# A change to a kernel

A Trainium2 kernel in raw Bass. Each change is traced through the code before it is run; then its result is given, and at the end why.

## The inputs

From the reference program:

~~~python
kernel_name = 'mk_decoder_preln_d1_seqx_r4_30eed7'
~~~

The reference program's inputs, by name, type and shape:

~~~text
x: float32 [8, 256, 256]
ctx_1024: float32 [8, 256, 256]
L0_attn_w1: float32 [256, 256]
L0_attn_w2: float32 [256, 256]
L0_attn_w3: float32 [256, 256]
L0_attn_conv_w: float32 [256, 1, 3]
L0_attn_conv_b: float32 [256]
L0_attn_A_w: float32 [512, 256]
L0_attn_A_b: float32 [512]
L0_attn_B_w: float32 [512, 256]
L0_attn_B_b: float32 [512]
L0_attn_C_w: float32 [256, 512]
L0_attn_C_b: float32 [256]
L0_attn_D_w: float32 [256, 256]
L0_attn_D_b: float32 [256]
L0_attn_dl_w: float32 [512, 256]
L0_attn_dl_b: float32 [512]
L0_xattn_WQ: float32 [256, 256]
L0_xattn_bQ: float32 [256]
L0_xattn_WK: float32 [256, 256]
L0_xattn_bK: float32 [256]
L0_xattn_WV: float32 [256, 256]
L0_xattn_bV: float32 [256]
L0_xattn_WO: float32 [256, 256]
L0_xattn_bO: float32 [256]
L0_ffn_router_w: float32 [8, 256]
L0_ffn_w1: float32 [8, 256, 1024]
L0_ffn_w2: float32 [8, 1024, 256]
~~~

## The kernel

This version passes the check below. Parts that the changes do not touch are left out, as marked.

~~~python
from contextlib import ExitStack
import concourse.bass as bass
from concourse import mybir
F32 = mybir.dt.float32
F32R = mybir.dt.float32r
BF16 = mybir.dt.bfloat16
F16 = mybir.dt.float16
U32 = mybir.dt.uint32
ALU = mybir.AluOpType
ACT = mybir.ActivationFunctionType
AX = mybir.AxisListType
P = 128
B, L, D = 8, 256, 256
N = B * L
DC = D // P
NT = N // P
BLK = 512
TPB = BLK // P
NBLK = N // BLK
HID = 512
HC = HID // P
HEADS, HD = 16, 16
SCALE = 1.0 / HD ** 0.5
E, K, FF = 8, 2, 1024
FC = FF // P
CAP = int(1.25 * N * K / E) + 1
ST = 6
SP_ = -(-CAP // (ST * 4)) * 4
# ... lines 29 to 34 left out
VP = 2 * HD
MIX = {}
# ... lines 37 to 52 left out
def memory(ctx, nc, prefix):
    def sb(name, shape, dt=F32):
        return ctx.enter_context(nc.sbuf_tensor(f"{prefix}_{name}", shape, dt))
    def pb(name, shape, dt=F32):
        return ctx.enter_context(nc.psum_tensor(f"{prefix}_{name}", shape, dt))
    return sb, pb
def ge(eng, sem, value):
    if value > 0:
        eng.wait_ge(sem, value)
class Chain:
    def __init__(self, eng, sem):
        self.eng, self.sem, self.n = eng, sem, 0
    def step(self, ins):
        self.n += 1
        ins.then_inc(self.sem, 1)
    def settled(self):
        self.eng.wait_ge(self.sem, self.n)
# ... lines 70 to 87 left out
    sb, _ = memory(ctx, nc, "c")
# ... lines 89 to 99 left out
def other_constants(pool, S, c):
# ... lines 101 to 113 left out
    for e in range(2):
        pool.affine_select(out=c["later"][:, e, :, :], in_=c["later"][:, e, :, :], compare_op=ALU.is_ge, fill=NEG,
                           base=P // 2 * e, pattern=[[-P // 2, 2], [1, P]], channel_multiplier=-1).then_inc(S["constant"], 1)
        pool.affine_select(out=c["laterT"][:, e, :, :], in_=c["laterT"][:, e, :, :], compare_op=ALU.is_ge, fill=NEG,
                           base=-P // 2 * e, pattern=[[P // 2, 2], [-1, P]], channel_multiplier=1).then_inc(S["constant"], 1)
    pool.affine_select(out=c["before"][:, :], in_=c["before"][:, :], compare_op=ALU.is_ge,
                       fill=0.0, base=-1, pattern=[[1, P]], channel_multiplier=-1).then_inc(S["constant"], 1)
RING = {"dl": (0, 2, 5, 8), "A": (1, 3, 6, 9), "B": (4, 7, 10, 11)}
HIGH_ORDER = ("w1", "dl_w", "A_w", "B_w", "D_w", "WQ", "w2")
# ... lines 123 to 129 stand in the diff
class Lead:
    def __init__(self, nc, ctx):
        sb, pb = memory(ctx, nc, "l")
        self.hi, self.lo = sb("hi", [P, AREA], F32R), sb("lo", [P, AREA], F32R)
        self.qkh, self.qkl = sb("qkh", [P, DC, BLK], F32R), sb("qkl", [P, DC, BLK], F32R)
# ... lines 135 to 142 left out
def lay(sp, A, M, lead, qd, kd, g):
    b, k = divmod(g, 2)
    ge(sp, A["st"], 3 * (g - ITEMS + 1))
    if g < ITEMS:
        sp.wait_ge(A["minus"], g + 1)
    if b % 2 == 0:
        sp.wait_ge(M["q_st"], 96 * (b // 2 + 1))
        sp.wait_ge(M["k_st"], 96 * (b // 2 + 1))
    for m, src in ((lead.q3[g % ITEMS], qd), (lead.k3[g % ITEMS], kd)):
        rows = src.rearrange("(k e s r p) n -> k e (s r) p n", k=DC, e=2, s=3, r=HD)
        for e in range(2):
            sp.dma_start(m[64 * e:64 * e + 3 * HD, :, :].bitcast(F32), rows[k, e][:, :, b * L:(b + 1) * L])\
                .then_inc(A[f"laid{g % ITEMS}"], 16)
# ... lines 156 to 161 left out
        at = 64 * e + 3 * HD
        sp.dma_start(lead.q3[g % ITEMS][at:at + 2, :, :].bitcast(F32),
                     md.rearrange("(g n e p) t -> g e n p t", n=2, e=2, p=4)[g, e]).then_inc(A[f"m_in{g % 2}"], 16)
def load_values(sp, A, M, lead, vd, b):
    ge(sp, A["pv"], 6 * (b - 1))
    if b < 2:
        sp.wait_ge(M["C"], DC * NBLK)
    if b % 2 == 0:
        sp.wait_ge(M["v_st"], 16 * (b // 2 + 1))
    sp.dma_start(lead.v32[b % 2].bitcast(F32), vd[b * L:(b + 1) * L, :].rearrange("(t p) v -> p t v", p=P))\
        .then_inc(A[f"v_in{b % 2}"], 16)
# ... lines 173 to 195 left out
        at = e * 4 * P + (p if s == 0 else p % 2) * keys
        mm = pe.matmul(lead.sbank[:, at:at + keys], q[rows, p, tok], kx[rows, p, 0:keys], start=False,
                       stop=True, skip_group_check=True)
    mm.then_inc(A["s"], 1)
def maxima(dve, A, lead, u):
    g, s = divmod(u, 3)
    dve.wait_ge(A["s"], u + 1)
    nm = lead.nm[g % 2]
    if s == 0:
        src, dst = lead.sbank[:, :].rearrange("q (e p k) -> q e p k", e=2, p=4), nm[:, :, :, 0]
    else:
        src, dst = lead.sbank[:, :].rearrange("q (e p k) -> q e p k", e=2, p=2), nm[:, :, 2 * s - 2:2 * s, 1]
    dve.tensor_reduce(dst, src, AX.X, ALU.max).then_inc(A["nm"], 1)
def turn_maxima(dve, A, own, lead, g):
    dve.wait_ge(A["nm"], 3 * g + 3)
    ge(dve, A["mx"], g)
    mx, flat = lead.mx, lead.nm[g % 2][:, :, :, :].rearrange("q e p t -> q (e p t)")
    own.step(dve.tensor_copy(mx[:, 0, :], flat))
    own.settled()
    own.step(dve.tensor_tensor(mx[:, 1, :], flat, mx[:, 0, :].bitcast(F32), ALU.subtract))
    own.settled()
    ge(dve, A["md"], 16 * (g - 1))
    dve.transpose(lead.mt[g % 2][:, :], mx[:, :, :].rearrange("q n c -> q (n c)").bitcast(F32)).then_inc(A["mx"], 1)
def mixer_and_projections(nc, sems, c, lead, x_sb, bo, a, disp, qd, kd, vd, md):
    with ExitStack() as ctx:
        sb, pb = memory(ctx, nc, "m")
        S, A = sems["m"], sems["a"]
        wh, wl = sb("wh", [P, WO_AT - AREA], F32R), sb("wl", [P, WO_AT - AREA], F32R)
        qkh, qkl = lead.qkh, lead.qkl
# ... lines 225 to 231 left out
        ve2, rstd2 = sb("ve2", [P, NT]), sb("rstd2", [P, NT])
# ... lines 233 to 249 left out
        def weights(name, k, m0, m):
            at, _, out = MIX[name]
            s = slice(at + k * out + m0, at + k * out + m0 + m)
            return high_part(s), low_part(s)
# ... lines 254 to 281 left out
        with nc.Block() as block:
            @block.sync
            def _(sp):
# ... lines 285 to 326 left out
                for dst, src in ((bq, a["L0_xattn_bQ"]), (bk, a["L0_xattn_bK"]), (bv[:, 0:D], a["L0_xattn_bV"].to_broadcast([P, D])),
                                 (bv[:, D:2 * D], a["L0_xattn_bV"].to_broadcast([P, D])),
                                 (bo, a["L0_xattn_bO"].to_broadcast([P, D]))):
                    sp.dma_start(dst[:, :], src).then_inc(S["in_rest"], 16)
                for i in range(NBLK + 1):
# ... lines 332 to 338 left out
                    if i == 1:
                        sp.wait_ge(S["blank"], 1)
                        for n in range(E):
                            sp.dma_start(disp[n * SLOTS:(n + 1) * SLOTS, :].rearrange("(p t) d -> p t d", t=ST),
# ... lines 343 to 351 stand in the diff
                load_maxima(sp, A, lead, md, 0)
# ... lines 353 to 356 left out
            def _(pool):
                def low_weights(names):
                    first, last = columns(names[0]).start, columns(names[-1]).stop
# ... lines 360 to 363 left out
                def power(n, ve, rstd, s):
                    pool.wait_ge(S["ve"], n)
                    pool.tensor_tensor(rstd[:, s], ve[:, s], c["mhalf"][:, s], ALU.pow).then_inc(S["rstd"], 1)
# ... lines 367 to 370 left out
                def low(name, out, src, high, high_sem, n, count):
                    pool.wait_ge(S[high_sem], count)
                    pool.tensor_tensor(out[:, n, :], src, high[:, n, :].bitcast(F32), ALU.subtract).then_inc(S[name], 1)
# ... lines 374 to 386 left out
                for i in range(NBLK + 2):
                    now, last = i < NBLK, 0 <= i - 1 < NBLK
# ... lines 389 to 407 left out
                        g_low(i, 2)
                        g_low(i, 3)
# ... lines 410 to 423 stand in the diff
            def _(act):
                def high_weights(names, sem):
                    first, last = columns(names[0]).start, columns(names[-1]).stop
                    act.wait_ge(S[sem[0]], sem[1])
                    act.activation(high_part(slice(first, last)), stage[:, first:last], ACT.Copy).then_inc(S["wh"], 1)
                def normed(i):
                    act.wait_ge(S["off1"], 1 if i == 1 else 2)
                    ge(act, S["xT"], DC * i)
                    ge(act, S["qT"], DC * (i - 2))
                    for t in range(TPB):
                        n = TPB * i + t
                        act.activation(xn[:, t, :], tile(n), ACT.Identity, bias=off1[:, n:n + 1], scale=rstd1[:, n:n + 1])\
                            .then_inc(S["xn"], 1)
                def x_high(i):
                    for k in range(DC):
                        act.wait_ge(S["xT"], DC * i + k + 1)
                        ge(act, S["v"], 2 * (i - 1))
                        act.activation(xbh[:, k, :], pair(i - 1, "T", k)[:, :], ACT.Copy).then_inc(S["xh"], 1)
                def before_conv(i, m):
                    act.wait_ge(S["w1"], DC * i + m + 1)
                    ge(act, S["conv"], DC * i)
                    ge(act, S["sl"], DC * i)
                    src = pair(i - 1, "W1", m)[:, :]
# ... lines 447 to 598 left out
            def _(pe):
# ... lines 600 to 650 left out
                def w2(i):
# ... lines 652 to 657 left out
                    for m in range(DC):
                        split_product(pe, pair(i + 1, "W2", m)[:, :], products("w2", m, (xah, xal))).then_inc(S["w2"], 1)
                def w3(i):
                    if i == 0:
                        pe.wait_ge(S["identr"], 1)
                    pe.wait_ge(S["zh"], DC * (i + 1))
# ... lines 664 to 670 stand in the diff
                            parts = []
                            for k in range(DC):
                                (h, l) = weights("w3", k, 0, D)
                                parts += [(zh[:, k, tok], h), (zh[:, k, tok], l), (zl[:, k, tok], h)]
                            for q, (lhs, rhs) in enumerate(parts[:-1]):
# ... lines 676 to 680 left out
                            mm = pe.matmul(out, *parts[-1], start=False, stop=True, skip_group_check=True)
                        mm.then_inc(S["w3"], 1)
# ... lines 683 to 689 left out
                def values(i):
                    ge(pe, S["x_out"], 2 * i)
                    pe.wait_ge(S["dx"], DC * (i + 1))
                    for n in range(2):
                        for j in range(2):
                            tok = slice((2 * n + j) * P, (2 * n + j + 1) * P)
                            mm = split_product(pe, pair(i, "V", n)[:, j * D:(j + 1) * D],
                                               [((xbh[:, k, tok], xbl[:, k, tok]), weights("WV", k, 0, D)) for k in range(DC)])
                        mm.then_inc(S["v"], 1)
                def queries(i):
                    pe.wait_ge(S["xh2"], DC * (i + 1))
                    pe.wait_ge(S["xl2"], DC * (i + 1))
# ... lines 702 to 708 stand in the diff
                        pe.wait_ge(S["ring"], 12 * NBLK)
                    mask(pe, A, c, lead, u)
                    scores(pe, A, lead, u)
                turn_x(0)
                w1(0)
                for i in range(NBLK + 2):
                    now, last = i < NBLK, 0 <= i - 1 < NBLK
                    if now:
                        chunk(i, "dl", 0)
# ... lines 718 to 725 stand in the diff
                    if i + 1 < NBLK:
# ... lines 727 to 732 left out
                    if i + 1 < NBLK:
                        w1(i + 1)
# ... lines 735 to 741 stand in the diff
                        chunk(i, "A", 3)
                        turn_c(i)
                        chunk(i, "B", 2)
                        chunk(i, "B", 3)
# ... lines 746 to 752 stand in the diff
                        mixed(i, 0)
# ... lines 754 to 763 stand in the diff
                def low_weights(first, last):
                    high_done(dve, first)
                    s = slice(columns(first).start, columns(last).stop)
                    dve.tensor_tensor(low_part(s), stage[:, s], high_part(s).bitcast(F32), ALU.subtract).then_inc(S["wlv"], 1)
                def first_normed():
                    dve.wait_ge(S["rstd"], 1)
                    for t in range(TPB):
                        dve.tensor_scalar(xn[:, t, :], tile(t), mom1[:, 0, t:t + 1], rstd1[:, t:t + 1],
                                          ALU.subtract, ALU.mult).then_inc(S["xn"], 1)
# ... lines 773 to 775 left out
                def statistics(st, mom, ve, n0, n1):
                    for n in range(n0, n1):
                        own.step(dve.bn_stats(st[:, n, :], tile(n)))
                    own.settled()
                    variance_and_mean(dve, own, S["ve"], st, mom, ve, slice(n0, n1))
                def offset(n, s):
                    dve.wait_ge(S["rstd"], n)
                    dve.scalar_tensor_tensor(off1[:, s], mom1[:, 0, s], -1.0, rstd1[:, s], ALU.mult, ALU.mult).then_inc(S["off1"], 1)
                def low(name, out, src, high, sem, n, count):
                    dve.wait_ge(S[sem], count)
                    dve.tensor_tensor(out[:, n, :], src, high[:, n, :].bitcast(F32), ALU.subtract).then_inc(S[name], 1)
# ... lines 787 to 819 left out
                    dve.scalar_tensor_tensor(e[:, n % 2, :], ring("A", m)[:, :], Ab[:, m:m + 1], e[:, n % 2, :],
                                             ALU.add, ALU.mult).then_inc(S["ring"], 1)
# ... lines 822 to 842 left out
                def summed(i, m):
# ... lines 844 to 848 left out
                    for b in range(2):
                        s = slice(b * L, (b + 1) * L)
                        src = pair(i, "C", m)[:, s]
# ... lines 852 to 857 left out
                def normed(i):
                    dve.wait_ge(S["rstd"], i + 4)
                    dve.wait_ge(S["xT"], DC * upto(i + 3))
                    for t in range(TPB):
                        n = TPB * i + t
                        dve.tensor_scalar(xn[:, t, :], tile(n), mom2[:, 0, n:n + 1], rstd2[:, n:n + 1],
                                          ALU.subtract, ALU.mult).then_inc(S["xn2"], 1)
                def biased_low(i, name, bias, period):
                    if i == 0:
# ... lines 867 to 874 stand in the diff
                            .then_inc(S[name.lower() + "l"], 1)
                def value(i, n):
# ... lines 877 to 880 left out
                    for s in range(2):
                        ins = dve.tensor_tensor(v_rows(n, s), v_heads(pair(i, "V", n), s), v_heads(bv, s), ALU.add)
# ... lines 883 to 890 left out
                dve.tensor_scalar(cw[:, :, :], cw[:, :, :], 0.5, None, ALU.mult).then_inc(S["half"], 1)
                dve.tensor_scalar(cb[:, :], cb[:, :], 0.5, None, ALU.mult).then_inc(S["half"], 1)
# ... lines 893 to 908 left out
                dve.tensor_scalar(stage[:, columns("w2")], stage[:, columns("w2")], 0.5, None, ALU.mult).then_inc(S["half"], 1)
                offset(2, slice(TPB, 2 * TPB))
                for i in range(NBLK + 2):
                    now, last = i < NBLK, 0 <= i - 1 < NBLK
# ... lines 913 to 927 left out
                    if i == 0:
                        dve.wait_ge(S["x2"], 16 * (NBLK - 2))
                        statistics(st1, mom1, ve1, 2 * TPB, NT)
                    if now:
                        delta(i, 2)
# ... lines 933 to 940 stand in the diff
                        gate(i - 1, 0)
                    if i + 1 < NBLK:
                        conv(i + 1, 1)
                    if last:
# ... lines 945 to 950 left out
                    if last and not now:
# ... lines 952 to 958 stand in the diff
                        silu(i + 1, 0)
                        silu(i + 1, 1)
                    if i == 0:
                        offset(3, slice(2 * TPB, NT))
# ... lines 963 to 967 left out
                        weighted(i, 3)
# ... lines 969 to 981 stand in the diff
                        normed(i - 1)
# ... lines 983 to 987 left out
                        last_sum(i, 0)
# ... lines 989 to 1000 stand in the diff
    HU = 2 * FC
    TU = 2 * DC
    FG = E * FC
# ... lines 1004 to 1010 stand in the diff
        A, S, R, F, M = sems["a"], sems["w"], sems["r"], sems["f"], sems["m"]
        q3, k3, v32 = lead.q3, lead.k3, lead.v32
        x3 = sb("x3", [P, NT, XW])
        rw, wo = sb("rw", [P, DC, E]), sb("wo", [P, DC, D])
        st, mom = sb("st", [P, TPB, 6]), sb("mom", [P, 4, TPB])
        ve, rstd, off = sb("ve", [P, TPB]), sb("rstd", [P, TPB]), sb("off", [P, TPB])
        xt = sb("xt", [P, DC, BLK])
# ... lines 1018 to 1025 left out
        s1 = [sb(f"s1_{n}", [P, W1]) for n in range(2)]
        s2 = [sb(f"s2_{n}", [P, W2]) for n in range(2)]
        w1h, w1l = sb("w1h", [P, W1], F32R), sb("w1l", [P, W1], F32R)
        w2h, w2l = sb("w2h", [P, W2], F32R), sb("w2l", [P, W2], F32R)
        with ExitStack() as early:
            sba, pba = memory(early, nc, "a")
            pr = [sba(f"pr{n}", [P, 8 * P]) for n in range(3)]
# ... lines 1033 to 1040 stand in the diff
        xh = [lead.hi[:, n * xw:(n + 1) * xw].rearrange("p (k s) -> p k s", k=DC) for n in range(2)]
        xl = [lead.lo[:, n * xw:(n + 1) * xw].rearrange("p (k s) -> p k s", k=DC) for n in range(2)]
# ... lines 1043 to 1051 left out
        def w1_piece(m, f):
            return m[:, :].rearrange("p (k f) -> p k f", k=DC)[:, :, f * P:(f + 1) * P]
        def w2_piece(m, f):
# ... lines 1055 to 1075 stand in the diff
                                 w1[e * D:(e + 1) * D, :].rearrange("(k p) f -> p k f", p=P)).then_inc(F[f"s1_{e % 2}"], 16)
                    ge(sp, F["w2l"], FC * (e - 1))
                    sp.dma_start(s2[e % 2][:, :].rearrange("p (k d) -> p k d", k=FC),
                                 w2[e * FF:(e + 1) * FF, :].rearrange("(k p) d -> p k d", p=P)).then_inc(F[f"s2_{e % 2}"], 16)
# ... lines 1080 to 1084 left out
                def store_base(i):
                    sp.wait_ge(S["base"], i + 1)
                    sp.dma_start(out[i * BLK:(i + 1) * BLK, :].rearrange("(t p) d -> p t d", p=P),
# ... lines 1088 to 1109 stand in the diff
                    if g % 4 == 0 and g >= 8:
                        store_base(g // 4 - 2)
# ... lines 1112 to 1120 left out
            def _(pool):
                def with_bias(i):
                    m = x_sb[:, i * TPB * D:(i + 1) * TPB * D].rearrange("p (t d) -> p t d", d=D)
                    pool.tensor_tensor(m, m, bo[:, :].unsqueeze(1).to_broadcast([P, TPB, D]), ALU.add).then_inc(S["xb"], 1)
                def power(i):
                    pool.wait_ge(S["ve"], i + 1)
                    pool.tensor_tensor(rstd[:, :], ve[:, :], c["mhalf"][:, 0:TPB], ALU.pow).then_inc(S["rstd"], 1)
                def base(i):
# ... lines 1129 to 1134 stand in the diff
                    if n == 0:
                        pool.wait_ge(S["tok"], 1)
# ... lines 1137 to 1142 left out
                def low_w1(e, f):
                    pool.wait_ge(F["w1h"], FC * e + f + 1)
# ... lines 1145 to 1151 left out
                def give(e, t):
# ... lines 1153 to 1159 left out
                    pool.indirect_dma_start(
                        out=out, out_offset=bass.IndirectOffsetOnAxis(ap=to[:, e % 3, t:t + 1], axis=0),
                        in_=y[e % 2][:, t, :], in_offset=None, bounds_check=N + SLOTS - 1, oob_is_err=True,
                        compute_op=ALU.add).then_inc(F["added"], 16)
                pool.iota(x3[:, :, TOK:TOK + 1].bitcast(U32), [[P, NT], [1, 1]], base=0, channel_multiplier=1)\
                    .then_inc(S["tok"], 1)
# ... lines 1166 to 1175 stand in the diff
                        if due(t, SEND + n) is not None:
                            scatter(due(t, SEND + n), n)
# ... lines 1178 to 1191 left out
            def _(act):
# ... lines 1193 to 1196 left out
                def normed(i, j):
                    act.wait_ge(S["off"], i + 1)
                    for t in (2 * j, 2 * j + 1):
                        act.activation(x3[:, TPB * i + t, 0:D], tile(x_sb, TPB * i + t), ACT.Identity,
                                       bias=off[:, t:t + 1], scale=rstd[:, t:t + 1]).then_inc(S["x3"], 1)
# ... lines 1202 to 1215 stand in the diff
                    f, k = divmod(n, DC)
                    act.wait_ge(F["T"], TU * e + n + 1)
                    ge(act, F["h"], HU * (e - 1))
                    act.activation(xh[e % 2][:, k, half(f)], tb[n % 2][:, 0:HALF], ACT.Copy).then_inc(F["xh"], 1)
# ... lines 1220 to 1223 left out
                def high(n):
# ... lines 1225 to 1227 left out
                    act.activation(hh[:, g % 3, half(u)], v[:, n % 4, :], ACT.Copy).then_inc(F["hh"], 1)
                def result(e, t):
                    if t < 2:
                        act.wait_ge(F["y"], 2 * e + 1)
                    else:
                        act.wait_ge(F["r"], FC * (e + 1))
                    act.wait_ge(F["ws"], e + 1)
                    ge(act, F["added"], 16 * ST * (e - 1))
                    act.activation(y[e % 2][:, t, :], eb[t // 2][0:SP_, (t % 2) * D:(t % 2 + 1) * D], ACT.Copy,
                                   scale=ws[:, e % 2, t:t + 1]).then_inc(F["y_act"], 1)
                for t in range(END):
# ... lines 1239 to 1251 stand in the diff
                    turned(0, n)
# ... lines 1253 to 1272 left out
            def _(pe):
# ... lines 1274 to 1278 left out
                def turned(n):
# ... lines 1280 to 1283 left out
                    for p, e in heads(g, s):
# ... lines 1285 to 1288 left out
                        at = e * 4 * P + (p if s == 2 else p % 2) * w
                        mm = pe.matmul(tbank[:, at:at + w], kx[rows, p, key], q[rows, p, tok], start=False, stop=True,
                                       skip_group_check=True)
                    mm.then_inc(A["st"], 1)
                def weigh(n):
                    g, s = divmod(n, 3)
# ... lines 1295 to 1301 stand in the diff
                        for j in range(4):
                            jj, e = divmod(j, 2)
# ... lines 1304 to 1310 stand in the diff
                def project(b):
# ... lines 1312 to 1321 stand in the diff
                            mm = pe.matmul(bank0[:, t * D:(t + 1) * D], ot[:, k, at:at + P], wo[:, k, :],
                                           start=k == 0, stop=k == DC - 1)
# ... lines 1324 to 1336 stand in the diff
                    pe.wait_ge(S["xt"], 2 * (i + 1))
                    ge(pe, R["i8"], TPB * i)
                    ge(pe, R["tmp"], i)
                    for t in range(TPB):
                        for k in range(DC):
                            mm = pe.matmul(lb[:, t * E:(t + 1) * E], xt[:, k, t * P:(t + 1) * P], rw[:, k, :],
                                           start=k == 0, stop=k == DC - 1)
                    mm.then_inc(S["lg"], 1)
                def ranks(i):
                    pe.wait_ge(R["both"], i + 1)
                    ge(pe, R["tmp"], i)
                    own = rb.rearrange("p (t e) -> p t e", t=TPB)
# ... lines 1349 to 1355 left out
                def turn(e, n):
# ... lines 1357 to 1360 left out
                    for t in range(3):
                        mm = pe.transpose(tb[n % 2][:, t * SP_:(t + 1) * SP_], rows[e % 2][:, 3 * f + t, k * P:(k + 1) * P],
# ... lines 1363 to 1377 left out
                def result(g):
# ... lines 1379 to 1382 left out
                    for t in range(ST):
# ... lines 1384 to 1389 left out
                        for a, b in ((hh, w2h), (hh, w2l), (hl, w2h)):
                            mm = pe.matmul(eb[t // 2][0:SP_, (t % 2) * D:(t % 2 + 1) * D], a[:, g % 3, s], w2_piece(b, f),
# ... lines 1392 to 1394 left out
                        if f == FC - 1 and t in (1, 3):
                            mm.then_inc(F["y"], 1)
                    mm.then_inc(F["r"], 1)
                for t in range(END):
# ... lines 1399 to 1403 left out
                    if t < NS:
# ... lines 1405 to 1412 stand in the diff
                    if due(t, LOGITS) is not None:
                        logits(due(t, LOGITS))
                    if due(t, RANKS) is not None:
                        ranks(due(t, RANKS))
# ... lines 1417 to 1430 left out
            @block.vector
# ... lines 1432 to 1455 stand in the diff
                    if j == 1:
                        dve.wait_ge(S["st"], TPB * (i + 1))
                        variance_and_mean(dve, own, S["ve"], st, mom, ve, slice(0, TPB))
                def offset(i):
                    dve.wait_ge(S["rstd"], i + 1)
                    dve.scalar_tensor_tensor(off[:, :], mom[:, 0, :], -1.0, rstd[:, :], ALU.mult, ALU.mult).then_inc(S["off"], 1)
                def choose(i):
                    mine = slice(TPB * i, TPB * (i + 1))
                    dve.wait_ge(S["lg"], i + 1)
                    for t in range(TPB):
                        step(dve.max(m8[:, t, :], lb[:, t * E:(t + 1) * E]))
                    settled()
                    for t in range(TPB):
                        dve.max_index(i8[:, t, :], m8[:, t, :], lb[:, t * E:(t + 1) * E]).then_inc(R["i8"], 1)
                    ge(dve, R["ex"], i)
                    dve.tensor_tensor(d[:, :], m8[:, :, 1], m8[:, :, 0], ALU.subtract).then_inc(R["d"], 1)
                    dve.wait_ge(R["i8"], TPB * (i + 1))
                    step(dve.tensor_copy(ef[:, :, :], i8[:, :, 0:K].rearrange("p t k -> p k t")))
                    settled()
                    step(dve.tensor_tensor(hot[:, :, :, :], ef[:, :, :].unsqueeze(3).to_broadcast([P, K, TPB, E]),
                                           c["iota"][:, :].unsqueeze(1).unsqueeze(1).to_broadcast([P, K, TPB, E]),
                                           ALU.is_equal))
# ... lines 1478 to 1483 stand in the diff
                    step(dve.reciprocal(wr[:, :], one[:, :]))
                    settled()
                    dve.tensor_tensor(x3[:, mine, WS], ex[:, :], wr[:, :], ALU.mult).then_inc(R["wr"], 1)
                    dve.wait_ge(R["wr"], 3 * i + 2)
                    dve.tensor_tensor(x3[:, mine, DW], wr[:, :], x3[:, mine, WS], ALU.subtract).then_inc(R["wr"], 1)
                def place(i):
                    mine = slice(TPB * i, TPB * (i + 1))
                    dve.wait_ge(R["rb"], i + 1)
                    counts = rb.rearrange("p (t e) -> p t e", t=TPB)
                    dve.tensor_tensor(tmp[:, :, :, :], counts.unsqueeze(1).to_broadcast([P, K, TPB, E]), hot[:, :, :, :],
                                      ALU.mult).then_inc(R["tmp"], 1)
                    dve.wait_ge(R["tmp"], i + 1)
                    step(dve.tensor_reduce(rank[:, :, :], tmp[:, :, :, :], AX.X, ALU.add))
                    settled()
                    step(dve.tensor_scalar(far[:, :, :], rank[:, :, :], float(CAP), float(FAR), ALU.is_ge, ALU.mult))
                    step(dve.scalar_tensor_tensor(at_[:, :, :], ef[:, :, :], float(SLOTS), rank[:, :, :], ALU.mult, ALU.add))
# ... lines 1500 to 1506 stand in the diff
                    dve.tensor_tensor(w2_piece(w2l, f), w2_piece(s2[e % 2], f), w2_piece(w2h, f).bitcast(F32), ALU.subtract)\
                        .then_inc(F["w2l"], 1)
# ... lines 1509 to 1522 left out
                def gate(n):
# ... lines 1524 to 1527 left out
                    dve.scalar_tensor_tensor(v[:, n % 4, :], th[:, n % 2, :], 1.0, hb[n % 3][:, 0:HALF],
                                             ALU.add, ALU.mult).then_inc(F["v"], 1)
# ... lines 1530 to 1539 left out
                for t in range(END):
                    u = t + LEAD
                    if u < NS:
                        maxima(dve, A, lead, u)
# ... lines 1544 to 1558 stand in the diff
                for n in range(TU):
                    turned(0, n)
                gate(0)
# ... lines 1562 to 1581 left out
def build(nc, a, out):
    with ExitStack() as ctx:
        sems = {phase: Sems(ctx, nc, phase) for phase in "mawrf"}
        sb, _ = memory(ctx, nc, "g")
        x_sb = sb("x", [P, NT * D])
        disp = nc.dram_tensor("disp", (E * SLOTS, XW), F32).ap()
        qd = nc.dram_tensor("qd", (3 * D, N), F32).ap()
        kd = nc.dram_tensor("kd", (3 * D, N), F32).ap()
        md = nc.dram_tensor("md", (2 * B * K * 8, L), F32).ap()
        vd = nc.dram_tensor("vd", (N, HEADS * VP), F32).ap()
        c = constants(nc, ctx)
        bo = sb("bo", [P, D])
        lead = Lead(nc, ctx)
# ... lines 1595 to 1633 left out
~~~

## The check

Each version is built for the chip and then run in the instruction-level simulator with its race detector on. The run must end, and the outputs must be finite and agree with the reference within bounds. A version can fail by a data race, a semaphore race, a deadlock, NaN or inf, wrong values, a read of memory that it has not written, or a refusal by the build. The simulator fills memory that was never written with NaN and refuses most reads of bytes that still belong to an earlier tile. The race detector takes semaphore waits and drains, with what follows from them, as order. Queue order serves between TensorE's matmuls and transposes, except in the row-tile case below; on another engine it does not order a compute instruction's write after an earlier compute instruction's read, whatever the distance. It also counts as data races, when nothing orders them, two engines on one PSUM bank and 32-partition quadrant, reads included; two matmuls from different row tiles of one tiling mode into one bank and quadrant; and two Pool instructions in which different Q7 cores both read or both write the same 16 partitions, the cores being counted from each operand's start partition. A wait on an engine's compute instruction covers its earlier compute instructions. Most reads of SBUF or PSUM bytes last written under another tensor's name are refused, padding included.

## Change 1, to the kernel above

~~~diff
--- before.py
+++ after.py
@@ -123,7 +123,7 @@
 LOW_VECTOR = ("w1", "dl_w", "A_w", "B_w", "D_w")
 LOW_GPSIMD = ("WQ", "w2")
 PAIRS = ("Q", "T", "D", "W1", "W2", "TC", "W3", "K", "V", "C", "TQ")
-LEAD = 7
+LEAD = 6
 ITEMS = 4
 LAID = 16 * 4
 AREA = MIX["w2"][0]
@@ -343,9 +343,9 @@
                                          c["blank"][:, :, :]).then_inc(S["blanked"], 16)
                     if i == NBLK - 1:
                         lay(sp, A, S, lead, qd, kd, 0)
-                        lay(sp, A, S, lead, qd, kd, 1)
+                lay(sp, A, S, lead, qd, kd, 1)
+                load_values(sp, A, S, lead, vd, 0)
                 lay(sp, A, S, lead, qd, kd, 2)
-                load_values(sp, A, S, lead, vd, 0)
                 lay(sp, A, S, lead, qd, kd, 3)
                 load_values(sp, A, S, lead, vd, 1)
                 store_maxima(sp, A, lead, md, 0)
@@ -410,14 +410,14 @@
                     if i + 1 < NBLK:
                         s_low(i + 1, 0)
                         s_low(i + 1, 1)
+                    if last:
+                        power(3 + i, ve2, rstd2, slice(TPB * (i - 1), TPB * i))
                     if i == NBLK - 1:
                         pool.wait_ge(S["made"], 12 * NBLK)
                         pool.wait_ge(S["D"], DC * NBLK)
                         pool.wait_ge(S["w1"], DC * NBLK)
                         for m in lead.k3:
                             pool.memset(m.bitcast(F32), -1.0).then_inc(A["minus"], 1)
-                    if last:
-                        power(3 + i, ve2, rstd2, slice(TPB * (i - 1), TPB * i))
                     if i == 0:
                         other_constants(pool, S, c)
             @block.scalar
@@ -664,7 +664,7 @@
                     pe.wait_ge(S["zl"], DC * (i + 1))
                     for n in range(2):
                         if i == NBLK - 1 and n == 1:
-                            unit(2)
+                            unit(1)
                         for j in range(2):
                             tok = slice((2 * n + j) * P, (2 * n + j + 1) * P)
                             out = pair(i + 1, "W3", n)[:, j * D:(j + 1) * D]
@@ -702,7 +702,7 @@
                     pe.wait_ge(S["hs"], DC * upto(i + 2))
                     for m in range(DC):
                         if i == NBLK - 1 and m == 1:
-                            unit(5)
+                            unit(4)
                         split_product(pe, pair(i + 2, "Q", m)[:, :], products("WQ", m, (xah, xal))).then_inc(S["q"], 1)
                 def unit(u):
                     if u == 0:
@@ -718,8 +718,6 @@
                         chunk(i, "A", 0)
                     if i >= 2:
                         queries(i - 2)
-                    if i == NBLK:
-                        unit(0)
                     if now:
                         chunk(i, "dl", 1)
                         chunk(i, "A", 1)
@@ -735,7 +733,7 @@
                     if last:
                         w2(i - 1)
                     if i == NBLK:
-                        unit(1)
+                        unit(0)
                     if now:
                         chunk(i, "B", 1)
                         chunk(i, "dl", 3)
@@ -746,7 +744,7 @@
                     if last:
                         w3(i - 1)
                     if i == NBLK:
-                        unit(3)
+                        unit(2)
                     if now:
                         keys(i)
                         values(i)
@@ -754,10 +752,10 @@
                     if last:
                         turn_q(i - 1)
                     if i == NBLK:
-                        unit(4)
+                        unit(3)
                     if now:
                         mixed(i, 1)
-                unit(6)
+                unit(5)
             @block.vector
             def _(dve):
                 own = Chain(dve, S["step"])
@@ -867,8 +865,7 @@
                         dve.wait_ge(S["in_rest"], 80)
                     for m in range(DC):
                         if name == "Q" and i == NBLK - 1 and m == 1:
-                            maxima(dve, A, lead, 5)
-                            turn_maxima(dve, A, own, lead, 1)
+                            maxima(dve, A, lead, 4)
                         dve.wait_ge(S[name.lower() + "h"], DC * i + m + 1)
                         dve.scalar_tensor_tensor(qkl[:, m, :], pair(period, name, m)[:, :], bias[:, m:m + 1],
                                                  qkh[:, m, :].bitcast(F32), ALU.add, ALU.subtract)\
@@ -933,8 +930,6 @@
                     if last and not now:
                         for m in range(DC):
                             last_low("ssml", xal, ssm, xah, "ssmh", i - 1, m)
-                    if i == NBLK:
-                        maxima(dve, A, lead, 0)
                     if i + 1 < NBLK:
                         conv(i + 1, 0)
                     if last:
@@ -952,7 +947,7 @@
                         for m in range(DC):
                             last_low("zl", zl, z, zh, "zh", i - 1, m)
                     if i == NBLK:
-                        maxima(dve, A, lead, 1)
+                        maxima(dve, A, lead, 0)
                     if now:
                         running(i, 2)
                     if i + 1 < NBLK:
@@ -969,13 +964,13 @@
                     if last:
                         residual(i - 1, 0)
                         if i == NBLK:
-                            maxima(dve, A, lead, 2)
-                            turn_maxima(dve, A, own, lead, 0)
+                            maxima(dve, A, lead, 1)
                         residual(i - 1, 1)
                         dve.wait_ge(S["x_out"], 2 * i)
                         statistics(st2, mom2, ve2, TPB * (i - 1), TPB * i)
                     if i == NBLK:
-                        maxima(dve, A, lead, 3)
+                        maxima(dve, A, lead, 2)
+                        turn_maxima(dve, A, own, lead, 0)
                     if now:
                         biased_low(i, "K", bk, i)
                     if last:
@@ -989,12 +984,13 @@
                     if last:
                         x2_low(i - 1)
                     if i == NBLK:
-                        maxima(dve, A, lead, 4)
+                        maxima(dve, A, lead, 3)
                     if now:
                         summed(i, 1)
                     if i == NBLK - 1:
                         last_sum(i, 1)
-                maxima(dve, A, lead, 6)
+                maxima(dve, A, lead, 5)
+                turn_maxima(dve, A, own, lead, 1)
 def attention_route_experts(nc, sems, c, lead, x_sb, bo, wo_w, router_w, qd, kd, vd, md, disp, w1, w2, out):
     W1 = DC * FF
     W2 = FC * D
@@ -1004,7 +1000,9 @@
     TOK, E0, DW, WS = D, D + 1, D + 2, D + 3
     GR = 2 * B
     NS = 3 * GR
-    PROJECT, BOTH, NORM, TURN, LOGITS, RANKS, SEND = 8, 14, 16, 18, 22, 24, 26
+    PROJECT, STATS = 8, 10
+    POWER, OFFSET, NORM, TURN, BASE, LOGITS = 17, 18, 19, 20, 21, 22
+    CHOOSE, RANKS, WEIGHTS, PLACE, SEND = 25, 26, 27, 31, 32
     END = 12 * (NBLK - 1) + SEND + TPB * K
     with ExitStack() as ctx:
         sb, pb = memory(ctx, nc, "w")
@@ -1033,8 +1031,8 @@
             po, rc = sba("po", [P, 2, DC * 4, VP]), sba("rc", [P, 2, DC * 4])
             on, ot = sba("on", [P, L]), sba("ot", [P, DC, BLK])
             tbank = pba("turned", [P, 8 * P])
-            obank = [pba(f"out{n}", [P, 4 * P]) for n in range(2)]
-            bank0, bank1 = pba("shared0", [P, 4 * P]), pba("shared1", [P, 4 * P])
+            obank, bank0 = pba("out", [P, 4 * P]), pba("projected", [P, 4 * P])
+            xbank, bank1 = pba("turned_x", [P, 4 * P]), pba("routing", [P, 4 * P])
         rows = [sb(f"rows{n}", [SP_, ST, XW]) for n in range(2)]
         ws, wm, to = sb("ws", [SP_, 2, ST]), sb("wm", [SP_, ST]), sb("to", [SP_, 3, ST], U32)
         xw, hw = DC * SLOTS, 3 * SLOTS
@@ -1055,21 +1053,25 @@
             return m[:, f * D:(f + 1) * D]
         def half(n):
             return slice(n * HALF, (n + 1) * HALF)
+        def loaded(e, f):
+            return 16 * (f + 1) if e == 0 else 16 * (e // 2 + (1 if e % 2 else FC))
         def due(t, offset):
             i, r = divmod(t - offset, 12)
             return i if r == 0 and 0 <= i < NBLK else None
-        def batch_due(t):
-            b, r = divmod(t - PROJECT, 6)
+        def batch_due(t, offset):
+            b, r = divmod(t - offset, 6)
             return b if r == 0 and 0 <= b < B else None
         with nc.Block(no_gpsimd_drain=True) as block:
             @block.sync
             def _(sp):
-                def queries():
+                def queries(e):
                     sp.wait_ge(M["ql"], DC * NBLK)
-                    for e in range(2):
-                        for n, part in enumerate((lead.qkh, lead.qkh, lead.qkl)):
-                            sp.dma_start(qd.rearrange("(k e s q) n -> e s q k n", k=DC, e=2, s=3)[e, n][:, :, N - BLK:N],
-                                         part[64 * e:64 * e + 64, :, :].bitcast(F32)).then_inc(M["q_st"], 16)
+                    for n, part in enumerate((lead.qkh, lead.qkh, lead.qkl)):
+                        sp.dma_start(qd.rearrange("(k e s q) n -> e s q k n", k=DC, e=2, s=3)[e, n][:, :, N - BLK:N],
+                                     part[64 * e:64 * e + 64, :, :].bitcast(F32)).then_inc(M["q_st"], 16)
+                def first_weights(f):
+                    sp.dma_start(w1_piece(s1[0], f), w1[0:D, f * P:(f + 1) * P].rearrange("(k p) f -> p k f", p=P)).then_inc(F["s1_0"], 16)
+                    sp.dma_start(w2_piece(s2[0], f), w2[f * P:(f + 1) * P, :]).then_inc(F["s2_0"], 16)
                 def weights(e):
                     ge(sp, F["w1l"], FC * (e - 1))
                     sp.dma_start(s1[e % 2][:, :].rearrange("p (k f) -> p k f", k=DC),
@@ -1088,22 +1090,24 @@
                                  x_sb[:, i * TPB * D:(i + 1) * TPB * D].rearrange("p (t d) -> p t d", d=D))\
                         .then_inc(S["based"], 16)
                 store_maxima(sp, A, lead, md, 1)
-                queries()
+                queries(0)
                 load_maxima(sp, A, lead, md, 1)
-                sp.dma_start(rw[:, :, :], router_w.rearrange("(k p) e -> p k e", p=P)).then_inc(S["rw"], 16)
-                for h in range(2):
-                    for j in range(4):
-                        at = 2 * HD * j + HD * h
-                        src = wo_w.rearrange("(k h j v) d -> h j v k d", k=DC, h=2, j=4)[h, j]
-                        sp.dma_start(wo[at:at + HD, :, :], src).then_inc(S["rw"], 16)
+                queries(1)
                 for g in range(2, GR):
                     if g + 2 < GR:
                         lay(sp, A, M, lead, qd, kd, g + 2)
                     store_maxima(sp, A, lead, md, g)
                     load_maxima(sp, A, lead, md, g)
-                    if g == 3:
-                        weights(0)
-                    if g == 6:
+                    if g == 2:
+                        sp.dma_start(rw[:, :, :], router_w.rearrange("(k p) e -> p k e", p=P)).then_inc(S["rw"], 16)
+                        for h in range(2):
+                            for j in range(4):
+                                at = 2 * HD * j + HD * h
+                                src = wo_w.rearrange("(k h j v) d -> h j v k d", k=DC, h=2, j=4)[h, j]
+                                sp.dma_start(wo[at:at + HD, :, :], src).then_inc(S["rw"], 16)
+                    if 0 <= g - 3 < FC:
+                        first_weights(g - 3)
+                    if g == GR - 2:
                         weights(1)
                     if g % 2 == 0 and g >= 4:
                         load_values(sp, A, M, lead, vd, g // 2)
@@ -1129,6 +1133,12 @@
                     pool.wait_ge(S["x3"], TPB * (i + 1))
                     m = x_sb[:, i * TPB * D:(i + 1) * TPB * D].rearrange("p (t d) -> p t d", d=D)
                     pool.tensor_tensor(m, m, x3[:, i * TPB:(i + 1) * TPB, 0:D], ALU.add).then_inc(S["base"], 1)
+                def divide(g):
+                    pool.wait_ge(A["po"], g + 1)
+                    pool.wait_ge(A["rc"], g + 1)
+                    ge(pool, A["o"], g)
+                    pool.tensor_tensor(on[:, :].rearrange("p (j h v) -> p h j v", h=2, v=HD), po[:, :, :, 0:HD],
+                                       rc[:, :, :].unsqueeze(3).to_broadcast([P, 2, 2 * 4, HD]), ALU.mult).then_inc(A["on"], 1)
                 def scatter(i, n):
                     t, k = divmod(n, K)
                     t += i * TPB
@@ -1166,10 +1176,12 @@
                 for i in range(NBLK):
                     with_bias(i)
                 for t in range(END):
-                    if due(t, BOTH) is not None:
-                        power(due(t, BOTH))
-                    if due(t, TURN) is not None:
-                        base(due(t, TURN))
+                    if t % 3 == 0 and 1 <= t // 3 <= GR:
+                        divide(t // 3 - 1)
+                    if due(t, POWER) is not None:
+                        power(due(t, POWER))
+                    if due(t, BASE) is not None:
+                        base(due(t, BASE))
                     if t % 6 == 3 and 1 <= t // 6 <= FC:
                         low_w1(0, t // 6 - 1)
                     for n in range(TPB * K):
@@ -1202,14 +1214,14 @@
                 def x3_copy(i, j):
                     act.wait_ge(S["xT"], 2 * i + j + 1)
                     ge(act, S["lg"], i)
-                    act.activation(xt[:, :, j * L:(j + 1) * L], bank0[:, :].rearrange("p (k t) -> p k t", k=DC), ACT.Copy)\
+                    act.activation(xt[:, :, j * L:(j + 1) * L], xbank[:, :].rearrange("p (k t) -> p k t", k=DC), ACT.Copy)\
                         .then_inc(S["xt"], 1)
                 def ratio(i):
                     act.wait_ge(R["d"], i + 1)
                     ge(act, R["wr"], 3 * i)
                     act.activation(ex[:, :], d[:, :], ACT.Exp).then_inc(R["ex"], 1)
                 def high_w1(e, f):
-                    act.wait_ge(F[f"s1_{e % 2}"], 16 * (e // 2 + 1))
+                    act.wait_ge(F[f"s1_{e % 2}"], loaded(e, f))
                     ge(act, F["h"], HU * (e - 1) + 2 * f + 2)
                     act.activation(w1_piece(w1h, f), w1_piece(s1[e % 2], f), ACT.Copy).then_inc(F["w1h"], 1)
                 def turned(e, n):
@@ -1239,13 +1251,13 @@
                     if t < NS:
                         exps(t)
                     for j in range(2):
-                        if due(t, NORM + 1 + j) is not None:
-                            normed(due(t, NORM + 1 + j), j)
+                        if due(t, NORM + j) is not None:
+                            normed(due(t, NORM + j), j)
                     for j in range(2):
                         if due(t, TURN + j) is not None:
                             x3_copy(due(t, TURN + j), j)
-                    if due(t, LOGITS) is not None:
-                        ratio(due(t, LOGITS))
+                    if due(t, CHOOSE + 1) is not None:
+                        ratio(due(t, CHOOSE + 1))
                     if t % 6 == 3 and 1 <= t // 6 <= FC:
                         high_w1(0, t // 6 - 1)
                 for n in range(TU):
@@ -1295,7 +1307,7 @@
                     b, k = divmod(g, 2)
                     pe.wait_ge(A["exp"], n + 1)
                     if s == 0:
-                        ge(pe, A["o"], g - 1)
+                        ge(pe, A["po"], g)
                         pe.wait_ge(A[f"v_in{b % 2}"], 16 * (b // 2 + 1))
                     t, w = (1, P) if s == 2 else (0, L)
                     for h in ((0, 1) if s == 2 else (s,)):
@@ -1304,7 +1316,7 @@
                             p = 2 * h + jj
                             at = e * 4 * P + (p if s == 2 else p % 2) * w
                             head = 8 * k + 2 * j + h
-                            mm = pe.matmul(obank[g % 2][32 * j:32 * j + 32, (h + 1) * L - w:(h + 1) * L],
+                            mm = pe.matmul(obank[32 * j:32 * j + 32, (h + 1) * L - w:(h + 1) * L],
                                            v32[b % 2][:, t, head * VP:(head + 1) * VP].bitcast(F32), pr[n % 3][:, at:at + w],
                                            start=s == 0, stop=True, skip_group_check=True)
                     mm.then_inc(A["pv"], 1)
@@ -1312,10 +1324,7 @@
                     if b == 0:
                         pe.wait_ge(S["rw"], 16 * 9)
                     pe.wait_ge(A["o"], 2 * b + 2)
-                    if b % 2 == 0:
-                        ge(pe, S["xt"], b)
-                    else:
-                        pe.wait_ge(S["x2"], b)
+                    ge(pe, S["x2"], b)
                     for t in range(2):
                         for k in range(DC):
                             at = (b % 2) * L + t * P
@@ -1324,13 +1333,10 @@
                     mm.then_inc(S["y"], 1)
                 def x3_turn(i, j):
                     pe.wait_ge(S["x3"], TPB * i + 2 * j + 2)
-                    if j == 0:
-                        pe.wait_ge(S["x2"], 2 * i + 2)
-                    else:
-                        pe.wait_ge(S["xt"], 2 * i + 1)
+                    ge(pe, S["xt"], 2 * i + j)
                     for k in range(DC):
                         for t in range(2):
-                            mm = pe.transpose(bank0[:, k * L + t * P:k * L + (t + 1) * P],
+                            mm = pe.transpose(xbank[:, k * L + t * P:k * L + (t + 1) * P],
                                               x3[:, TPB * i + 2 * j + t, k * P:(k + 1) * P], c["ident"][:, :])
                     mm.then_inc(S["xT"], 1)
                 def logits(i):
@@ -1405,8 +1411,8 @@
                         turned(t)
                     if u < NS:
                         scores(pe, A, lead, u)
-                    if batch_due(t) is not None:
-                        project(batch_due(t))
+                    if batch_due(t, PROJECT) is not None:
+                        project(batch_due(t, PROJECT))
                     for j in range(2):
                         if due(t, TURN + j) is not None:
                             x3_turn(due(t, TURN + j), j)
@@ -1432,24 +1438,24 @@
             def _(dve):
                 own = Chain(dve, R["step"])
                 step, settled = own.step, own.settled
-                def divide(g):
+                def invert(g):
+                    dve.wait_ge(A["pv"], 3 * g + 3)
+                    ge(dve, A["on"], g)
+                    dve.transpose(po[:, :, :, :].rearrange("p h j r -> p (h j r)"), obank[:, :]).then_inc(A["po"], 1)
+                    dve.wait_ge(A["po"], g + 1)
+                    dve.reciprocal(rc[:, :, :], po[:, :, :, HD]).then_inc(A["rc"], 1)
+                def turn_back(g):
                     b, k = divmod(g, 2)
-                    dve.wait_ge(A["pv"], 3 * g + 3)
-                    step(dve.transpose(po[:, :, :, :].rearrange("p h j r -> p (h j r)"), obank[g % 2][:, :]))
-                    settled()
-                    step(dve.reciprocal(rc[:, :, :], po[:, :, :, HD]))
-                    settled()
-                    step(dve.tensor_tensor(on[:, :].rearrange("p (j h v) -> p h j v", h=2, v=HD), po[:, :, :, 0:HD],
-                                           rc[:, :, :].unsqueeze(3).to_broadcast([P, 2, 2 * 4, HD]), ALU.mult))
-                    settled()
+                    dve.wait_ge(A["on"], g + 1)
                     ge(dve, S["y"], b - 1)
                     dve.transpose(ot[:, k, (b % 2) * L:(b % 2 + 1) * L], on[:, :]).then_inc(A["o"], 1)
                 def x2(b):
-                    i, j = divmod(b, 2)
-                    dve.wait_ge(S["xb"], i + 1)
+                    dve.wait_ge(S["xb"], b // 2 + 1)
                     dve.wait_ge(S["y"], b + 1)
                     m = x_sb[:, 2 * b * D:(2 * b + 2) * D]
                     dve.tensor_tensor(m, bank0[:, :], m, ALU.add).then_inc(S["x2"], 1)
+                def statistics(b):
+                    i, j = divmod(b, 2)
                     dve.wait_ge(S["x2"], b + 1)
                     for t in (2 * j, 2 * j + 1):
                         dve.bn_stats(st[:, t, :], tile(x_sb, TPB * i + t)).then_inc(S["st"], 1)
@@ -1478,6 +1484,8 @@
                     settled()
                     dve.tensor_tensor(both[:, mine, :], hot[:, 0, :, :], hot[:, 1, :, :], ALU.add).then_inc(R["both"], 1)
                     dve.tensor_copy(x3[:, mine, E0], ef[:, 0, :]).then_inc(R["wr"], 1)
+                def gates(i):
+                    mine = slice(TPB * i, TPB * (i + 1))
                     dve.wait_ge(R["ex"], i + 1)
                     step(dve.tensor_scalar(one[:, :], ex[:, :], 2.0, 2.0, ALU.mult, ALU.add))
                     settled()
@@ -1500,7 +1508,7 @@
                     settled()
                     dve.tensor_tensor(si[:, :, mine], at_[:, :, :], far[:, :, :], ALU.add).then_inc(R["si"], 1)
                 def split_w2(e, f):
-                    dve.wait_ge(F[f"s2_{e % 2}"], 16 * (e // 2 + 1))
+                    dve.wait_ge(F[f"s2_{e % 2}"], loaded(e, f))
                     ge(dve, F["r"], FC * (e - 1) + f + 1)
                     step(dve.tensor_copy(w2_piece(w2h, f), w2_piece(s2[e % 2], f)))
                     settled()
@@ -1544,15 +1552,21 @@
                     if u < NS and u % 3 == 2:
                         turn_maxima(dve, A, own, lead, u // 3)
                     if t % 3 == 0 and 1 <= t // 3 <= GR:
-                        divide(t // 3 - 1)
-                    if batch_due(t) is not None:
-                        x2(batch_due(t))
-                    if due(t, NORM) is not None:
-                        offset(due(t, NORM))
-                    if due(t, LOGITS) is not None:
-                        choose(due(t, LOGITS))
-                    if due(t, RANKS + 1) is not None:
-                        place(due(t, RANKS + 1))
+                        invert(t // 3 - 1)
+                    if t % 3 == 1 and 1 <= t // 3 <= GR:
+                        turn_back(t // 3 - 1)
+                    if batch_due(t, PROJECT) is not None:
+                        x2(batch_due(t, PROJECT))
+                    if batch_due(t, STATS) is not None:
+                        statistics(batch_due(t, STATS))
+                    if due(t, OFFSET) is not None:
+                        offset(due(t, OFFSET))
+                    if due(t, CHOOSE) is not None:
+                        choose(due(t, CHOOSE))
+                    if due(t, WEIGHTS) is not None:
+                        gates(due(t, WEIGHTS))
+                    if due(t, PLACE) is not None:
+                        place(due(t, PLACE))
                     if t % 6 == 5 and 1 <= t // 6 <= FC:
                         split_w2(0, t // 6 - 1)
                 slot_weights(0)
~~~

### Trace

1. Hunks in order.
- LEAD 7→6.
- Mixer sync: `lay(1)` leaves the block loop and `load_values(0)` moves ahead of `lay(2)`.
- Mixer Pool: `power` moves before the `lead.k3` memsets (`minus`).
- Mixer PE and DVE: units 0..6 become 0..5 with shifted places, and the two `turn_maxima` calls move.
- Offsets are retimed (STATS, POWER, OFFSET, BASE, CHOOSE, WEIGHTS, PLACE).
- PSUM: two `obank` become one; `xbank` is added.
- `queries` is split by `e`.
- Expert 0's weights become eight pairs of DMAs (`first_weights`) on `s1_0` and `s2_0`, read with `loaded(e, f)`.
- `divide` goes to Pool, between `invert` and `turn_back` on DVE.
- `project` and `x3_turn` get new waits. `statistics` and `gates` are split out.

2. Mixer units: can PE and DVE wait on each other? PE runs w2(3), unit(0), then w3(3) with unit(1) at n == 1, unit(2), turn_q, unit(3), queries(3) with unit(4) at m == 1, and unit(5). DVE runs the zl work, maxima 0, residual 0, maxima 1, residual 1, maxima 2, `turn_maxima` 0, normed, maxima 3, maxima 4 inside Q at m == 1, then maxima 5 and `turn_maxima` 1. Each unit u after unit(0) needs maxima u-1, which DVE reaches from PE work already issued. For unit(1), residual 0 follows the n == 0 increment of `w3`, which PE issues before it. Six units give two complete groups, matching LEAD = 6, and phase two starts at u = 6.

3. Mixer sync and Pool. `lay(0)` needs `minus` ≥ 1, now behind `power(6)`, which needs `ve` from DVE `statistics` of block 2. In the printed DVE order that call stands before `biased_low(i, "K", ...)` of block 3, so it does not need the sync stores after `lay(0)`. Part of the sync loop is left out; no printed line forms a cycle. The later `lay` and `load_values` calls keep their own waits.

4. PSUM: `tbank` has 4 KiB (two banks); `obank`, `bank0`, `xbank` and `bank1` have one each. The old set was also two plus four banks, so the total is unchanged.

5. Single `obank`: may PE overwrite it while DVE reads? `weigh` at s == 0 has `ge(pe, A["po"], g)`, and `po` increments on the transpose that reads the bank. For g = 1 it waits for the first transpose. That access is ordered. `invert(g)` overwrites `po` and `rc` only after `ge(dve, A["on"], g)`, and `divide` waits for both `po` and `rc`. Pool overwrites `on` after `ge(pool, A["o"], g)`. Its operands `po`, `rc` and `on` are SBUF tensors, legal for Pool. `turn_back(g)` waits `on` ≥ g+1.

6. Project: `project(0)` at t = 8 needs `o` ≥ 2, and `turn_back(1)` runs at t = 7. For b = 7, t = 50 against `turn_back(15)` at t = 49. `ge(pe, S["x2"], b)` covers the previous read of `bank0`. In `x3_turn`, `ge(pe, S["xt"], 2 * i + j)` covers ACT's previous read of `xbank`.

7. Retimed routing, block 0: statistics(1) t = 16, power 17, offset 18, normed 19 and 20, turns 20 and 21, base 21, logits 22, choose 25, ratio and ranks 26, gates 27, place 31, scatter from 32. Each producer stands no later than its consumer. Does `offset(1)` at t = 30 overwrite `off` while ACT reads it? DVE's `choose(0)` at t = 25 waits `lg`, which follows `xt`, `xT` and `x3`, so normed(0) is finished. `rstd` rewritten by Pool at t = 29 follows `base(0)`, which waited on `x3`. `mom` rewritten at t = 28 is read by `offset(0)`, whose `off1`-like result fed that same `choose` chain, so it is finished too.

8. Split queries: `lay` on even b waits multiples of 96 on `q_st`. Six DMAs still make up the last block, and `queries(1)` stands before every later `lay`. The final value 384 is the sum of all of them, and the three earlier groups stored out of the same `qkh` and `qkl`, whose reuse lies in left-out lines.

9. Weights of expert 0. `first_weights(f)` runs at g = f+3 for f = 0..7 and each does `.then_inc(F["s1_0"], 16)` and `.then_inc(F["s2_0"], 16)`. Totals are 128 each. For e = 2, `loaded` gives 16*(1+8) = 144, and for e = 1 it gives 16, so the counts agree. The bytes of the pieces are disjoint by f.

10. Is the partial count 16*(f+1) tied to piece f? ACT's `high_w1(0, 0)` at t = 9 waits `s1_0` ≥ 16. SP issues piece 0 at g = 3 and piece 1 at g = 4. Between them stand `lay(6)` (`ge(sp, A["st"], 9)`, turned at t = 8), store_maxima(4) (maxima u = 14, DVE t = 8) and load_maxima(4). These follow PE and DVE up to about t = 8 and the maxima DMAs; none follows the completion of piece 0 or ACT's wait at t = 9. Thus both DMAs may be in flight while the wait is open.

11. Does the DMA queue order them? The Trainium skill's DMA page says completion is not FIFO per issuing engine. It adds that two in-flight DMAs sharing one semaphore let a wait for the first be filled by the second's early engine increments. So 16 can be reached by a mixture, and piece 0 may still be partly unlanded when ACT copies it.

12. A middle trip is wider: for f = 3 ACT waits 64 at t = 27, while piece 4 is issued at g = 7, near t = 17, and piece 6 at g = 9, near t = 23. The waits for f = 0..2 do not hold SP back until the wait for f = 3 has passed. `split_w2(0, f)` at t = 6f+11 waits `s2_0` the same way. Only f = 7 (128) needs every increment. The old code had one DMA of 16 per expert here, with `ge(sp, F["w1l"], FC * (e - 1))` before the next on the same parity. Elsewhere `laid{g % ITEMS}`, `m_in{g % 2}` and `v_in{b % 2}` split overlapping loads by semaphore; this one does not.

13. Weighing: the reordered pipeline closes in the printed waits. The certain structural defect is an intermediate threshold on a semaphore fed by several unordered DMAs; the possible stale read of `s1[0]` or `s2[0]` is its consequence. The forecast is a semaphore race on `s1_0` or `s2_0`, unless the detector takes same-queue DMA increments as ordered.

Verdict before the run: it fails with a semaphore race (chance of passing: 14 in 100).

### Result

The version failed with a semaphore race.

~~~text
SemaphoreRace: Activation (I-3720) waits for semaphore $198 f_s1_0 >= 16, which can be met by SP (I-2859) (incremented it to 16) and also by SP (I-2871) (incremented it to 32): on hardware the wait may pass after either.
~~~

## Trying a fix

Steps 10 and 11 found this: Activation I-3720 is `high_w1(0, 0)` waiting for 16, SP I-2859 is piece 0's `w1` DMA, and SP I-2871 is piece 1's, reaching 32. Step 12's `s2_0` needs the same mending; each piece must wait until the earlier ones have landed.

~~~diff
--- before.py
+++ after.py
@@ -1071,4 +1071,6 @@
                                      part[64 * e:64 * e + 64, :, :].bitcast(F32)).then_inc(M["q_st"], 16)
                 def first_weights(f):
+                    ge(sp, F["s1_0"], 16 * f)
+                    ge(sp, F["s2_0"], 16 * f)
                     sp.dma_start(w1_piece(s1[0], f), w1[0:D, f * P:(f + 1) * P].rearrange("(k p) f -> p k f", p=P)).then_inc(F["s1_0"], 16)
                     sp.dma_start(w2_piece(s2[0], f), w2[f * P:(f + 1) * P, :]).then_inc(F["s2_0"], 16)
~~~

Piece f's increments now follow the full 16 * f on both semaphores, so a wait for any earlier piece cannot count them. SP waits only for DMAs that it already issued, which depend on no later SP work, so no cycle appears. No semaphore or buffer is added, and expert 2's 144 still agrees. The remaining risk is a second fault hidden in the retimed pipeline or in left-out lines. Chance of passing: 80 in 100.

The patched version passed the check.

The run confirms that ordering each piece after the earlier ones on `s1_0` and `s2_0` cures the fault; the patched version was not run on a chip. The `s2_0` wait was not tested alone. "cannot count them" is wrong: a late wait may find a higher count, safely. "must wait" is one choice. Given up is the overlap between successive pieces.

## Why change 1 failed

For a wait for at least a count, a further increment is safe when it is ordered after the wait or after the increments that the wait counted. Here it was ordered after neither. The old kernel was safe: one load incremented `s1_0` for expert 0, and expert 2's load waited for `w1l` ≥ 8.

The Trainium skill's DMA page gives the ground for the chip: completion is not FIFO per issuing engine. A chip could therefore copy stale bytes of `s1[0]`; that was not run.

The trace in hindsight. Steps 10 and 11 decided it. Recounted, 144 for e = 2, t = 27 for f = 3 and t = 6f+11 for `split_w2` hold. Steps 2, 3 and 8 rest partly on left-out lines, as does the claim in step 10 about `load_maxima`. The result settles step 13's doubt: the detector does not take DMA increments of one queue as ordered. The patched version leaves the retimed mixer, the single `obank` and the Pool `divide` as the change wrote them, and it passed the check.

To carry over. When several DMAs share a semaphore, as the pieces of a split load do here, check for each intermediate threshold whether a DMA beyond those it counts can be issued before that wait has passed and before the counted ones have landed; if it can, the count does not identify the DMAs that have landed.
